# A change to a kernel

A Trainium2 kernel in Tile. Each change is traced through the code before it is run; then its result is given, and at the end why.

## The inputs

From the reference program:

~~~python
kernel_name = 'mk_conv_preact_d4_conv_nhwc192_a7f274'
~~~

The reference program's inputs, by name, type and shape:

~~~text
x: float32 [4, 64, 64, 192]
L0_conv_in_proj_w: float32 [4, 768, 192]
L0_conv_conv_w: float32 [4, 384, 4]
L0_conv_conv_b: float32 [4, 384]
L0_conv_x_proj_w: float32 [4, 44, 384]
L0_conv_dt_proj_w: float32 [4, 384, 12]
L0_conv_dt_proj_b: float32 [4, 384]
L0_conv_A_log: float32 [4, 384, 16]
L0_conv_D_skip: float32 [4, 384]
L0_conv_out_proj_w: float32 [4, 192, 384]
L0_conv_fc_w: float32 [192, 768]
L0_conv_fc_b: float32 [192]
L1_conv_in_proj_w: float32 [768, 192]
L1_conv_conv_w: float32 [384, 1, 3, 3]
L1_conv_conv_b: float32 [384]
L1_conv_x_proj_w: float32 [44, 384]
L1_conv_dt_w: float32 [384, 12]
L1_conv_dt_b: float32 [384]
L1_conv_A_logs: float32 [384, 16]
L1_conv_Ds: float32 [384]
L1_conv_ln_w: float32 [384]
L1_conv_ln_b: float32 [384]
L1_conv_out_proj_w: float32 [192, 384]
L2_conv_in_proj_w: float32 [192, 384]
L2_conv_conv_w: float32 [192, 1, 3, 3]
L2_conv_conv_b: float32 [192]
L2_conv_x_proj_w: float32 [4, 192, 44]
L2_conv_dt_w: float32 [4, 12, 192]
L2_conv_dt_b: float32 [4, 192]
L2_conv_A_logs: float32 [4, 192, 16]
L2_conv_Ds: float32 [4, 192]
L2_conv_ln_g: float32 [192]
L2_conv_ln_b: float32 [192]
L2_conv_out_w: float32 [192, 192]
L3_conv_in_proj_w: float32 [768, 192]
L3_conv_conv_w: float32 [384, 1, 3, 3]
L3_conv_conv_b: float32 [384]
L3_conv_x_proj_weight: float32 [4, 44, 384]
L3_conv_dt_projs_weight: float32 [4, 384, 12]
L3_conv_dt_projs_bias: float32 [4, 384]
L3_conv_A_logs: float32 [1536, 16]
L3_conv_Ds: float32 [1536]
L3_conv_ln_gamma: float32 [384]
L3_conv_ln_beta: float32 [384]
L3_conv_out_proj_w: float32 [192, 384]
~~~

## The kernel

This version passes the check below.

~~~python
from contextlib import ExitStack, contextmanager
import concourse.bass as bass
import concourse.tile as tile
from concourse import mybir
from concourse.masks import make_identity
F32 = mybir.dt.float32
AF = mybir.ActivationFunctionType
ALU = mybir.AluOpType
AX = mybir.AxisListType
PSUM = bass.MemoryType.PSUM
DRAM = bass.MemoryType.DRAM
NLE = "natural_log_exp_and_others"
NB, C, H, W = 4, 192, 64, 64
L = H * W
HP = 96
T = 512
NCH = L // T
R = T // W
NS = 16
DR = 12
NG = 4
NT = 2
POOL_SHORT = 2, 7
POOL_LONG = 1, 3
GN_EPS = 1e-5
LN_EPS = 1e-5
def img(ap):
    return ap.rearrange("p (h w) -> p h w", w=W)
def rows(ap):
    return ap.rearrange("p (r w) -> p r w", w=W)
class Net:
    def __init__(self, tc, d, const):
        self.tc, self.nc, self.d = tc, tc.nc, d
        self.pinned = {}
        nc = self.nc
        self.ident = const.tile([128, 128], F32, tag="ident", name="ident")
        make_identity(nc, self.ident)
        self.gmat = const.tile([HP, HP], F32, tag="gmat", name="gmat")
        nc.sync.dma_start(self.gmat, d["gmat"])
        self.mean_w = {}
        for p, n in ((128, 384), (96, 192)):
            m = const.tile([p, p], F32, tag=f"mean{n}", name=f"mean{n}")
            nc.vector.memset(m, 1.0 / n)
            self.mean_w[n] = m
    @contextmanager
    def behind(self, instructions):
        with ExitStack() as stack:
            for i in instructions:
                stack.enter_context(self.tc.issue_after(i.ins))
            yield
    def load_x(self, pool, x_src, key):
        x = pool.tile([HP, 2, L], F32, tag="x", name=f"x_{key}")
        for q in range(4):
            s = slice(q * (L // 4), (q + 1) * (L // 4))
            self.nc.sync.dma_start(x[:, :, s], x_src[:, :, s])
        return x
    def rsqrt(self, pool, out, v, shape, key):
        nc = self.nc
        t = pool.tile(shape, F32, tag="rsq", name=f"rsq_{key}")
        nc.scalar.activation(t, v, AF.Ln)
        nc.scalar.activation(out, t, AF.Exp, scale=-0.5)
        nc.vector.tensor_tensor(t, out, out, ALU.mult)
        nc.vector.tensor_tensor(t, t, v, ALU.mult)
        nc.vector.tensor_scalar(t, t, -0.5, 1.5, ALU.mult, ALU.add)
        nc.vector.tensor_tensor(out, out, t, ALU.mult)
    def stats(self, keep, pool, pp, x, key):
        nc = self.nc
        sums = pool.tile([HP, 2], F32, tag="sums", name=f"sums_{key}")
        nc.vector.tensor_reduce(sums, x, AX.X, ALU.add)
        ps = pp.tile([HP, 2], F32, tag="gps", bufs=1, name=f"gm_{key}")
        nc.tensor.matmul(ps, self.gmat, sums, start=True, stop=True)
        mean = keep.tile([HP, 2], F32, tag="mean", name=f"mean_{key}")
        nc.vector.tensor_copy(mean, ps)
        neg = pool.tile([HP, 2], F32, tag="neg", name=f"neg_{key}")
        nc.vector.tensor_scalar(neg, mean, -1.0, None, ALU.mult)
        part = pool.tile([HP, 2, 4], F32, tag="part", name=f"part_{key}")
        for k in range(2):
            for q in range(4):
                n = L // 4
                junk = pool.tile([HP, n], F32, tag="junk", bufs=2, name=f"junk_{key}{k}{q}")
                nc.scalar.activation(
                    junk, x[:, k, q * n : (q + 1) * n], AF.Square, bias=neg[:, k : k + 1],
                    accum_out=part[:, k, q : q + 1],
                )
        sq = pool.tile([HP, 2], F32, tag="sums", name=f"sq_{key}")
        nc.vector.tensor_reduce(sq, part, AX.X, ALU.add)
        ps = pp.tile([HP, 2], F32, tag="gps", bufs=1, name=f"gv_{key}")
        nc.tensor.matmul(ps, self.gmat, sq, start=True, stop=True)
        v = pool.tile([HP, 2], F32, tag="gvar", name=f"v_{key}")
        nc.vector.tensor_scalar(v, ps, GN_EPS, None, ALU.add)
        rstd = keep.tile([HP, 2], F32, tag="rstd", name=f"rstd_{key}")
        self.rsqrt(pool, rstd, v, [HP, 2], f"g{key}")
        return mean, rstd
    def normalize(self, out, x, norm):
        mean, rstd = norm
        for k in range(2):
            self.nc.vector.tensor_scalar(
                out[:, k], x[:, k], mean[:, k : k + 1], rstd[:, k : k + 1],
                ALU.subtract, ALU.mult,
            )
    def conv(self, pool, pp, xn, xc, sums, P, nb, w_u, cpack, taps, shape, interior, borders, snake, key):
        nc = self.nc
        k = len(taps)
        r0, c0 = interior
        wu = pool.tile([HP, 2, nb * P], F32, tag="wu", name=f"wu_{key}")
        nc.sync.dma_start(wu, w_u)
        cp = pool.tile([P, nb, cpack.shape[-1]], F32, tag="cp", name=f"cp_{key}")
        nc.sync.dma_start(cp, cpack)
        def silu(o, v, b):
            bias = cp[:, b, k : k + 1]
            if not snake:
                return nc.scalar.activation(o, v, AF.Silu, bias=bias)
            nc.scalar.activation(o[:, 0::2, :], v[:, 0::2, :], AF.Silu, bias=bias)
            return nc.scalar.activation(o[:, 1::2, ::-1], v[:, 1::2, :], AF.Silu, bias=bias)
        done = []
        for b in [*range(1, nb), 0]:
            pad = pool.tile([P, *shape], F32, tag="pad", bufs=nb, name=f"pad_{key}{b}")
            for sl in borders:
                nc.gpsimd.memset(pad[(slice(None), *sl)], 0.0)
            for ch in range(NCH):
                pu = pp.tile([P, T], F32, tag="pu", bufs=4, name=f"pu_{key}{b}{ch}")
                for h in range(2):
                    nc.tensor.matmul(
                        pu, wu[:, h, b * P : (b + 1) * P], xn[:, h, ch * T : (ch + 1) * T],
                        start=h == 0, stop=h == 1,
                    )
                nc.scalar.copy(pad[:, r0 + ch * R : r0 + (ch + 1) * R, c0 : c0 + W], rows(pu))
            if b:
                acc = img(sums[:, b, :])
                for i, (tr, tcol) in enumerate(taps):
                    v = pad[:, tr : tr + H, tcol : tcol + W]
                    if i == 0:
                        nc.vector.tensor_scalar(acc, v, cp[:, b, :1], None, ALU.mult)
                    else:
                        nc.vector.scalar_tensor_tensor(
                            acc, v, cp[:, b, i : i + 1], acc, ALU.mult, ALU.add
                        )
                done.append(silu(img(xc[:, b, :]), acc, b))
                continue
            diag = pool.tile([P, k, P], F32, tag="diag", name=f"dg_{key}")
            nc.vector.tensor_tensor(
                diag,
                self.ident[:P, None, :P].to_broadcast([P, k, P]),
                cp[:, b, :k, None].to_broadcast([P, k, P]),
                ALU.mult,
            )
            for ch in range(NCH):
                pc = pp.tile([P, T], F32, tag="pc", bufs=3, name=f"pc_{key}{ch}")
                for i, (tr, tcol) in enumerate(taps):
                    nc.tensor.matmul(
                        pc, diag[:, i, :],
                        pad[:, tr + ch * R : tr + (ch + 1) * R, tcol : tcol + W],
                        start=i == 0, stop=i == k - 1,
                    )
                done.append(silu(rows(xc[:, b, ch * T : (ch + 1) * T]), rows(pc), b))
        return done
    def conv1d(self, pool, pp, xn, xc, sums, w_u, cpack, cols, rev, key):
        taps = [6 - k if rev else k for k in range(4)]
        if cols:
            return self.conv(
                pool, pp, xn, xc, sums, 128, 3, w_u, cpack, [(t, 0) for t in taps], (H + 6, W), (3, 0),
                [(slice(0, 3),), (slice(H + 3, H + 6),)], False, key,
            )
        return self.conv(
            pool, pp, xn, xc, sums, 128, 3, w_u, cpack, [(0, t) for t in taps], (H, W + 6), (0, 3),
            [(slice(None), slice(0, 3)), (slice(None), slice(W + 3, W + 6))], False, key,
        )
    def conv2d(self, pool, pp, xn, xc, sums, P, nb, w_u, cpack, snake, key):
        return self.conv(
            pool, pp, xn, xc, sums, P, nb, w_u, cpack, [(i, j) for i in range(3) for j in range(3)],
            (H + 2, W + 2), (1, 1),
            [(slice(0, 1),), (slice(H + 1, H + 2),),
             (slice(1, H + 1), slice(0, 1)), (slice(1, H + 1), slice(W + 1, W + 2))],
            snake, key,
        )
    def keep(self, ins):
        engine = ins.ins.engine
        prev = self.pinned.get(engine)
        if prev is not None:
            self.tc.add_manual_dep(
                ins.ins, prev.name,
                mybir.DependencyInfo(mybir.DependencyClass.NoSync, mybir.DependencyReason.DATA),
                reason="program order",
            )
        self.pinned[engine] = ins.ins
        return ins
    def scans(self, sp, pp, dp, xc, y, P, nb, dirs, short, snake):
        nc, keep = self.nc, self.keep
        zeros = None
        if short:
            zeros = sp.tile([P, NT, R], F32, tag="zeros", bufs=1, name=f"zeros_{dirs[0][3]}")
            keep(nc.vector.memset(zeros, 0.0))
        def view(t, b, ci, cols):
            if cols:
                return img(t[:, b, :])[:, :, ci * R : (ci + 1) * R].rearrange("p h w -> p w h")
            return rows(t[:, b, ci * T : (ci + 1) * T])
        class Direction:
            pass
        def direction(i):
            w, cols, rev, key = dirs[i]
            o = Direction()
            o.cols, o.rev, o.key, o.first = cols, rev, key, i == 0
            o.xw = sp.tile([P, nb, DR + 2 * NS], F32, tag="xw", bufs=2, name=f"xw_{key}")
            keep(nc.sync.dma_start(o.xw, w["x"]))
            o.dtw = sp.tile([DR, nb * P], F32, tag="dtw", bufs=2, name=f"dtw_{key}")
            keep(nc.sync.dma_start(o.dtw, w["dt"]))
            o.vec = vec = sp.tile([P, nb, 2 + NS], F32, tag="vec", bufs=2, name=f"vec_{key}")
            keep(nc.sync.dma_start(vec, w["vec"]))
            if w.get("twice"):
                keep(nc.vector.tensor_tensor(vec[:, :, 0:1], vec[:, :, 0:1], vec[:, :, 0:1], ALU.add))
            o.A = sp.tile([P, nb, NS], F32, tag="A", bufs=2, name=f"A_{key}")
            keep(nc.scalar.activation(o.A, vec[:, :, 2:], AF.Exp))
            keep(nc.vector.tensor_scalar(o.A, o.A, -1.0, None, ALU.mult))
            o.dgD = sp.tile([P, nb, P], F32, tag="dgD", bufs=2, name=f"dgD_{key}")
            keep(nc.gpsimd.tensor_tensor(
                o.dgD,
                self.ident[:P, None, :P].to_broadcast([P, nb, P]),
                vec[:, :, 1:2].to_broadcast([P, nb, P]),
                ALU.mult,
            ))
            if not short:
                o.carry = sp.tile([P, nb, NS], F32, tag="carry", bufs=2, name=f"carry_{key}")
                keep(nc.gpsimd.memset(o.carry, 0.0))
            return o
        class Chunk:
            pass
        chunks = []
        for i in range(len(dirs)):
            for ci in range(NCH)[:: -1 if dirs[i][2] else 1]:
                c = Chunk()
                c.i, c.ci, c.key = i, ci, f"{dirs[i][3]}{ci}"
                chunks.append(c)
        def p_dir(c):
            prev = chunks[c.n - 1].o if c.n else None
            c.o = prev if prev and chunks[c.n - 1].i == c.i else direction(c.i)
            c.B, c.C, c.py = {}, {}, {}
        def p_px(c):
            c.px = pp.tile([DR + 2 * NS, T], F32, tag="pxd", bufs=1, name=f"px_{c.key}")
            for b in range(nb):
                keep(nc.tensor.matmul(
                    c.px, c.o.xw[:, b, :], view(xc, b, c.ci, c.o.cols), start=b == 0, stop=b == nb - 1
                ))
        def p_dbl(c):
            c.dbl = sp.tile([DR + 2 * NS, T], F32, tag="dbl", bufs=2, name=f"dbl_{c.key}")
            keep(nc.scalar.copy(c.dbl, c.px))
            c.bc = dp.tile([2 * NS, T], F32, tag="bc", bufs=3, name=f"bc_{c.key}")
            keep(nc.sync.dma_start(c.bc, c.dbl[DR:, :]))
            c.delta = sp.tile([P, nb, T], F32, tag="delta", bufs=2, name=f"delta_{c.key}")
        def p_pd(b):
            def f(c):
                c.pd = pp.tile([P, T], F32, tag="pxd", bufs=1, name=f"pd_{c.key}{b}")
                keep(nc.tensor.matmul(
                    c.pd, c.o.dtw[:, b * P : (b + 1) * P], c.dbl[:DR, :], start=True, stop=True
                ))
            return f
        def p_pre(b):
            def f(c):
                keep(nc.scalar.activation(c.delta[:, b, :], c.pd, AF.Identity, bias=c.o.vec[:, b, 0:1]))
            return f
        def p_softplus(c):
            keep(nc.scalar.activation(c.delta, c.delta, AF.Softplus))
        def p_du(c):
            c.du = sp.tile([P, nb, T], F32, tag="du", bufs=2, name=f"du_{c.key}")
            x = xc.rearrange("p b (h w) -> p b h w", w=W)
            if c.o.cols:
                x = x[:, :, :, c.ci * R : (c.ci + 1) * R].rearrange("p b h w -> p b w h")
            else:
                x = x[:, :, c.ci * R : (c.ci + 1) * R, :]
            du, delta = (v.rearrange("p b (r w) -> p b r w", w=W) for v in (c.du, c.delta))
            keep(nc.gpsimd.tensor_tensor(du, delta, x, ALU.mult))
        prepare = [p_dir, p_px, p_dbl]
        for b in range(nb):
            prepare += [p_pd(b), p_pre(b)]
        prepare += [p_softplus, p_du]
        def load(c, g):
            s = g * NG
            c.B[g] = sp.tile([P, NG, T], F32, tag="B", bufs=2, name=f"B_{c.key}_{g}")
            keep(nc.sync.dma_start(c.B[g], c.bc[s : s + NG, :].partition_broadcast(P)))
            c.C[g] = sp.tile([P, NG, T], F32, tag="C", bufs=2, name=f"C_{c.key}_{g}")
            keep(nc.sync.dma_start(c.C[g], c.bc[NS + s : NS + s + NG, :].partition_broadcast(P)))
        class Tile:
            pass
        per_chunk = NS // NT * nb
        share = POOL_SHORT if short else POOL_LONG
        tiles = []
        for n, c in enumerate(chunks):
            c.n = n
            for j in range(NS // NT):
                for b in range(nb):
                    t = Tile()
                    t.c, t.b, t.j, t.n0 = c, b, j, j * NT
                    t.g, t.half = t.n0 // NG, j % (NG // NT)
                    k = len(tiles)
                    t.pool_c = (k + 1) * share[0] // share[1] > k * share[0] // share[1]
                    t.key = f"{c.key}_{t.n0}{b}"
                    tiles.append(t)
        def decay(t):
            c, o = t.c, t.c.o
            t.dA = pp.tile([P, NT, T], F32, tag="dA", bufs=2, name=f"dA_{t.key}")
            for n in range(NT):
                k = t.n0 + n
                keep(nc.scalar.activation(
                    t.dA[:, n, :], c.delta[:, t.b, :], AF.Exp, scale=o.A[:, t.b, k : k + 1]
                ))
            if short:
                starts = t.dA.rearrange("p n (s w) -> p n s w", w=W)[:, :, :, W - 1 if o.rev else 0]
                keep(nc.scalar.copy(starts, zeros))
        def inflow(t):
            s = t.half * NT
            t.u = sp.tile([P, NT, T], F32, tag="u", bufs=3, name=f"u_{t.key}")
            keep(nc.gpsimd.tensor_tensor(
                t.u, t.c.du[:, t.b, None, :].to_broadcast([P, NT, T]),
                t.c.B[t.g][:, s : s + NT, :], ALU.mult,
            ))
        def scan(t):
            o = t.c.o
            t.h = t.dA
            if t.pool_c:
                t.h = sp.tile([P, NT, T], F32, tag="h", bufs=2, name=f"h_{t.key}")
            if short:
                af, uf, hf = (x.rearrange("p n t -> p (n t)") for x in (t.dA, t.u, t.h))
                if o.rev:
                    af, uf, hf = af[:, ::-1], uf[:, ::-1], hf[:, ::-1]
                keep(nc.vector.tensor_tensor_scan(hf, af, uf, 0.0, ALU.mult, ALU.add))
                return
            for n in range(NT):
                af, uf, hf = t.dA[:, n, :], t.u[:, n, :], t.h[:, n, :]
                if o.rev:
                    af, uf, hf = af[:, ::-1], uf[:, ::-1], hf[:, ::-1]
                k = t.n0 + n
                keep(nc.vector.tensor_tensor_scan(
                    hf, af, uf, o.carry[:, t.b, k : k + 1], ALU.mult, ALU.add
                ))
        def save_carry(t):
            o = t.c.o
            keep(nc.scalar.copy(
                o.carry[:, t.b, t.n0 : t.n0 + NT], t.h[:, :, 0 if o.rev else T - 1]
            ))
        def outflow(t, engine):
            s = t.half * NT
            t.cm = sp.tile([P, NT, T], F32, tag="c", bufs=3, name=f"c_{t.key}")
            keep(engine.tensor_tensor(t.cm, t.h, t.c.C[t.g][:, s : s + NT, :], ALU.mult))
        def total(t):
            c, b = t.c, t.b
            if t.j == 0:
                py = pp.tile([P, T], F32, tag=f"py{b}", bufs=1, name=f"py_{c.key}_{b}")
                c.py[b] = py
                keep(nc.tensor.matmul(
                    py, c.o.dgD[:, b, :], view(xc, b, c.ci, c.o.cols), start=True, stop=False
                ))
                if not c.o.first:
                    keep(nc.tensor.matmul(
                        py, self.ident[:P, :P], view(y, b, c.ci, c.o.cols), start=False, stop=False
                    ))
            for n in range(NT):
                keep(nc.tensor.matmul(
                    c.py[b], self.ident[:P, :P], t.cm[:, n, :], start=False, stop=t.n0 + n == NS - 1
                ))
        def store(t):
            c = t.c
            o, ps = view(y, t.b, c.ci, c.o.cols), rows(c.py[t.b])
            if snake:
                keep(nc.scalar.copy(o[:, 0::2, :], ps[:, 0::2, :]))
                keep(nc.scalar.copy(o[:, 1::2, ::-1], ps[:, 1::2, :]))
            else:
                keep(nc.scalar.copy(o, ps))
        first = chunks[0]
        for f in prepare:
            f(first)
        load(first, 0)
        at = {2 + (per_chunk - 7) * i // (len(prepare) - 1): f for i, f in enumerate(prepare)}
        assert len(at) == len(prepare)
        N = len(tiles)
        decay(tiles[0])
        inflow(tiles[0])
        inflow(tiles[1])
        late = None
        for s in range(N + 1):
            t = tiles[s] if s < N else None
            if s + 1 < N:
                decay(tiles[s + 1])
            if t:
                scan(t)
            if s + 4 < N and tiles[s + 4].b == 0 and tiles[s + 4].half == 0:
                load(tiles[s + 4].c, tiles[s + 4].g)
            if s + 2 < N:
                inflow(tiles[s + 2])
            if s and tiles[s - 1].pool_c:
                outflow(tiles[s - 1], nc.gpsimd)
            if t and not t.pool_c:
                outflow(t, nc.vector)
            if t and not short:
                save_carry(t)
            if s:
                total(tiles[s - 1])
                if tiles[s - 1].j == NS // NT - 1:
                    store(tiles[s - 1])
            if t and t.c.n + 1 < len(chunks):
                f = at.get(s - t.c.n * per_chunk)
                if f:
                    f(chunks[t.c.n + 1])
    def layernorm(self, pool, pp, y, P, nb, gamma, key):
        nc = self.nc
        ones = self.mean_w[P * nb]
        for ch in range(NCH):
            s = slice(ch * T, (ch + 1) * T)
            k = f"{key}{ch}"
            pm = pp.tile([P, T], F32, tag="pm", bufs=2, name=f"pm_{k}")
            for b in range(nb):
                nc.tensor.matmul(pm, ones, y[:, b, s], start=b == 0, stop=b == nb - 1)
            sq = pool.tile([P, nb, T], F32, tag="sq", bufs=2, name=f"sq_{k}")
            for b in range(nb):
                nc.vector.tensor_tensor(y[:, b, s], y[:, b, s], pm, ALU.subtract)
                nc.scalar.activation(sq[:, b, :], y[:, b, s], AF.Square)
            pv = pp.tile([P, T], F32, tag="pv", bufs=2, name=f"pv_{k}")
            for b in range(nb):
                nc.tensor.matmul(pv, ones, sq[:, b, :], start=b == 0, stop=b == nb - 1)
            v = pool.tile([P, T], F32, tag="v", bufs=2, name=f"v_{k}")
            nc.vector.tensor_scalar(v, pv, LN_EPS, None, ALU.add)
            r = pool.tile([P, T], F32, tag="r", bufs=2, name=f"r_{k}")
            self.rsqrt(pool, r, v, [P, T], k)
            for b in range(nb):
                nc.vector.scalar_tensor_tensor(
                    y[:, b, s], y[:, b, s], gamma[:, b, :], r, ALU.mult, ALU.mult
                )
    def gate_out(self, pool, pp, y, P, nb, wz, wo, beta, x_src, norm, acc_src, bias, dst, key):
        nc = self.nc
        for ch in range(NCH):
            s = slice(ch * T, (ch + 1) * T)
            k = f"{key}{ch}"
            x = pool.tile([HP, 2, T], F32, tag="gx", bufs=3, name=f"gx_{k}")
            nc.sync.dma_start(x, x_src[:, :, s])
            acc = x
            if acc_src is not x_src:
                acc = pool.tile([HP, 2, T], F32, tag="ga", bufs=3, name=f"ga_{k}")
                nc.sync.dma_start(acc, acc_src[:, :, s])
            xn = pool.tile([HP, 2, T], F32, tag="gn", bufs=2, name=f"gn_{k}")
            self.normalize(xn, x, norm)
            o = pool.tile([P, nb, T], F32, tag="go", bufs=2, name=f"go_{k}")
            for b in range(nb):
                pz = pp.tile([P, T], F32, tag="pz", bufs=3, name=f"pz_{k}{b}")
                for h in range(2):
                    nc.tensor.matmul(
                        pz, wz[:, h, b * P : (b + 1) * P], xn[:, h, :], start=h == 0, stop=h == 1
                    )
                z = pool.tile([P, T], F32, tag="gz", bufs=3, name=f"gz_{k}{b}")
                nc.scalar.activation(z, pz, AF.Silu)
                if beta is None:
                    nc.vector.tensor_tensor(o[:, b, :], y[:, b, s], z, ALU.mult)
                else:
                    nc.vector.scalar_tensor_tensor(
                        o[:, b, :], y[:, b, s], beta[:, b, :], z, ALU.add, ALU.mult
                    )
            res = pool.tile([HP, 2, T], F32, tag="gr", bufs=3, name=f"gr_{k}")
            for h in range(2):
                po = pp.tile([HP, T], F32, tag="po", bufs=2, name=f"po_{k}{h}")
                for b in range(nb):
                    nc.tensor.matmul(
                        po, wo[:, b, h * HP : (h + 1) * HP], o[:, b, :],
                        start=b == 0, stop=b == nb - 1,
                    )
                if bias is None:
                    nc.vector.tensor_tensor(res[:, h, :], po, acc[:, h, :], ALU.add)
                else:
                    nc.vector.scalar_tensor_tensor(
                        res[:, h, :], po, bias[:, h, :], acc[:, h, :], ALU.add, ALU.add
                    )
            nc.sync.dma_start(dst[:, :, s], res)
    def layer0(self, x_src, dst, dp):
        tc, nc, d = self.tc, self.nc, self.d
        P, nb = 128, 3
        with tc.tile_pool(name="a_keep", bufs=1) as keep:
            norm = None
            for i in range(4):
                key = f"a{i}"
                cols, rev = i >= 2, i % 2 == 1
                xc = keep.tile([P, nb, L], F32, tag="xc", name=f"xc_{key}")
                y = keep.tile([P, nb, L], F32, tag="y", name=f"y_{key}")
                with tc.tile_pool(name=f"{key}_p1", bufs=1) as pool, tc.tile_pool(
                    name=f"{key}_p1ps", bufs=1, space=PSUM
                ) as pp:
                    x = self.load_x(pool, x_src, key)
                    if norm is None:
                        nc.scalar.preload_act_table_set(NLE)
                        norm = self.stats(keep, pool, pp, x, key)
                    self.normalize(x, x, norm)
                    silu = self.conv1d(
                        pool, pp, x, xc, y,
                        d["a_in"][i].rearrange("(k p) m -> p k m", p=HP)[:, :, :384],
                        d["a_conv"][i].rearrange("(b p) k -> p b k", p=P),
                        cols, rev, key,
                    )
                with tc.tile_pool(name=f"{key}_p2", bufs=1) as sp, tc.tile_pool(
                    name=f"{key}_p2ps", bufs=1, space=PSUM
                ) as pp:
                    with self.behind(silu):
                        self.keep(nc.scalar.preload_act_table_set(NLE))
                    w = {
                        "x": d["a_x"][i].rearrange("(b p) k -> p b k", p=P),
                        "dt": d["a_dt"][i],
                        "vec": d["a_vec"][i].rearrange("(b p) k -> p b k", p=P),
                    }
                    self.scans(sp, pp, dp, xc, y, P, nb, [(w, cols, rev, key)], True, False)
                with tc.tile_pool(name=f"{key}_p3", bufs=1) as pool, tc.tile_pool(
                    name=f"{key}_p3ps", bufs=1, space=PSUM
                ) as pp:
                    wz = pool.tile([HP, 2, 384], F32, tag="wz", name=f"wz_{key}")
                    nc.sync.dma_start(
                        wz, d["a_in"][i].rearrange("(k p) m -> p k m", p=HP)[:, :, 384:]
                    )
                    ow = pool.tile([HP, 2, 384], F32, tag="ow", name=f"ow_{key}")
                    nc.sync.dma_start(ow, d["a_out"][i].rearrange("(k p) m -> p k m", p=HP))
                    part = (i + 2) % 4 * C
                    fw = pool.tile([HP, 2, C], F32, tag="fw", name=f"fw_{key}")
                    nc.sync.dma_start(
                        fw, d["a_fc"][part : part + C, :].rearrange("(k p) m -> p k m", p=HP)
                    )
                    wo = pool.tile([P, nb, C], F32, tag="wo", name=f"wo_{key}")
                    for b in range(nb):
                        pw = pp.tile([P, C], F32, tag="pw", bufs=1, name=f"pw_{key}{b}")
                        for h in range(2):
                            nc.tensor.matmul(
                                pw, ow[:, h, b * P : (b + 1) * P], fw[:, h, :],
                                start=h == 0, stop=h == 1,
                            )
                        nc.scalar.copy(wo[:, b, :], pw)
                    bias = None
                    if i == 0:
                        bias = pool.tile([HP, 2, 1], F32, tag="fcb", name=f"fcb_{key}")
                        nc.sync.dma_start(bias, d["a_fcb"].rearrange("(k p) o -> p k o", p=HP))
                    self.gate_out(
                        pool, pp, y, P, nb, wz, wo, None, x_src, norm,
                        x_src if i == 0 else dst, bias, dst, key,
                    )
    def layer(self, name, x_src, dst, dp, P, nb, dirs, snake, twice):
        tc, nc, d = self.tc, self.nc, self.d
        inner = P * nb
        cv = d[f"{name}_conv"].rearrange("(b p) k -> p b k", p=P)
        w_in = d[f"{name}_in"].rearrange("(k p) m -> p k m", p=HP)
        with tc.tile_pool(name=f"{name}_keep", bufs=1) as keep:
            xc = keep.tile([P, nb, L], F32, tag="xc", name=f"xc_{name}")
            y = keep.tile([P, nb, L], F32, tag="y", name=f"y_{name}")
            with tc.tile_pool(name=f"{name}_p1", bufs=1) as pool, tc.tile_pool(
                name=f"{name}_p1ps", bufs=1, space=PSUM
            ) as pp:
                x = self.load_x(pool, x_src, name)
                nc.scalar.preload_act_table_set(NLE)
                norm = self.stats(keep, pool, pp, x, name)
                self.normalize(x, x, norm)
                silu = self.conv2d(
                    pool, pp, x, xc, y, P, nb, w_in[:, :, :inner], cv, snake, name
                )
            with tc.tile_pool(name=f"{name}_p2", bufs=1) as sp, tc.tile_pool(
                name=f"{name}_p2ps", bufs=1, space=PSUM
            ) as pp:
                with self.behind(silu):
                    self.keep(nc.scalar.preload_act_table_set(NLE))
                jobs = []
                for k, cols, rev in dirs:
                    w = {
                        "x": d[f"{name}_x"][k].rearrange("(b p) m -> p b m", p=P),
                        "dt": d[f"{name}_dt"][k],
                        "vec": d[f"{name}_vec"][k].rearrange("(b p) m -> p b m", p=P),
                        "twice": twice,
                    }
                    jobs.append((w, cols, rev, f"{name}{k}"))
                self.scans(sp, pp, dp, xc, y, P, nb, jobs, False, snake)
            with tc.tile_pool(name=f"{name}_p3", bufs=1) as pool, tc.tile_pool(
                name=f"{name}_p3ps", bufs=1, space=PSUM
            ) as pp:
                ln = pool.tile([P, nb, 2], F32, tag="ln", name=f"ln_{name}")
                nc.sync.dma_start(ln, d[f"{name}_ln"].rearrange("(b p) k -> p b k", p=P))
                self.layernorm(pool, pp, y, P, nb, ln[:, :, 0:1], name)
            with tc.tile_pool(name=f"{name}_p4", bufs=1) as pool, tc.tile_pool(
                name=f"{name}_p4ps", bufs=1, space=PSUM
            ) as pp:
                ln = pool.tile([P, nb, 2], F32, tag="ln", name=f"lnb_{name}")
                nc.sync.dma_start(ln, d[f"{name}_ln"].rearrange("(b p) k -> p b k", p=P))
                wz = pool.tile([HP, 2, inner], F32, tag="wz", name=f"wz_{name}")
                nc.sync.dma_start(wz, w_in[:, :, inner:])
                wo = pool.tile([P, nb, C], F32, tag="wo", name=f"wo_{name}")
                nc.sync.dma_start(wo, d[f"{name}_out"].rearrange("(b p) m -> p b m", p=P))
                self.gate_out(
                    pool, pp, y, P, nb, wz, wo, ln[:, :, 1:2], x_src, norm, x_src, None, dst, name
                )
def halves(ap):
    return ap.rearrange("(k p) t -> p k t", p=HP)
def net(tc, d):
    layers = "abcd"
    with tc.tile_pool(name="const", bufs=1) as const, tc.tile_pool(
        name="xs", bufs=1, space=DRAM
    ) as xs, tc.tile_pool(name="bcs", bufs=1, space=DRAM) as dp:
        n = Net(tc, d, const)
        for im in range(NB):
            x = [halves(d["x"][im])]
            for l in range(len(layers) - 1):
                x.append(halves(xs.tile([C, L], F32, tag=f"x{l}", name=f"x{l}")))
            x.append(halves(d["out"][im]))
            four = [(0, False, False), (1, False, True), (2, True, False), (3, True, True)]
            last = [(0, False, False), (1, True, False), (2, False, True), (3, True, True)]
            for l, name in enumerate(layers):
                if name == "a":
                    n.layer0(x[l], x[l + 1], dp)
                elif name == "b":
                    n.layer("b", x[l], x[l + 1], dp, 128, 3, four[:1], True, False)
                elif name == "c":
                    n.layer("c", x[l], x[l + 1], dp, 96, 2, four, False, True)
                else:
                    n.layer("d", x[l], x[l + 1], dp, 128, 3, last, False, False)
def laid_out(v):
    import numpy as np
    def cat(*parts):
        return np.concatenate(parts, axis=-1)
    a = {k[8:]: np.asarray(x) for k, x in v.items() if k.startswith("L0_conv_")}
    b = {k[8:]: np.asarray(x) for k, x in v.items() if k.startswith("L1_conv_")}
    c = {k[8:]: np.asarray(x) for k, x in v.items() if k.startswith("L2_conv_")}
    e = {k[8:]: np.asarray(x) for k, x in v.items() if k.startswith("L3_conv_")}
    col = lambda x: x[..., None]
    group = np.arange(HP) // 6
    out = {
        "x": np.asarray(v["x"]).transpose(0, 3, 1, 2).reshape(NB, C, L),
        "gmat": ((group[:, None] == group[None, :]) / (6.0 * L)).astype(np.float32),
        "a_in": a["in_proj_w"].transpose(0, 2, 1),
        "a_conv": cat(a["conv_w"], col(a["conv_b"])),
        "a_x": a["x_proj_w"].transpose(0, 2, 1),
        "a_dt": a["dt_proj_w"].transpose(0, 2, 1),
        "a_vec": cat(col(a["dt_proj_b"]), col(a["D_skip"]), a["A_log"]),
        "a_out": a["out_proj_w"],
        "a_fc": a["fc_w"].T,
        "a_fcb": col(a["fc_b"]),
        "b_in": b["in_proj_w"].T,
        "b_conv": cat(b["conv_w"].reshape(384, 9), col(b["conv_b"])),
        "b_x": b["x_proj_w"].T[None],
        "b_dt": b["dt_w"].T[None],
        "b_vec": cat(col(b["dt_b"]), col(b["Ds"]), b["A_logs"])[None],
        "b_ln": cat(col(b["ln_w"]), col(b["ln_b"])),
        "b_out": b["out_proj_w"].T,
        "c_in": c["in_proj_w"],
        "c_conv": cat(c["conv_w"].reshape(192, 9), col(c["conv_b"])),
        "c_x": c["x_proj_w"],
        "c_dt": c["dt_w"],
        "c_vec": cat(col(c["dt_b"]), col(c["Ds"]), c["A_logs"]),
        "c_ln": cat(col(c["ln_g"]), col(c["ln_b"])),
        "c_out": c["out_w"],
        "d_in": e["in_proj_w"].T,
        "d_conv": cat(e["conv_w"].reshape(384, 9), col(e["conv_b"])),
        "d_x": e["x_proj_weight"].transpose(0, 2, 1),
        "d_dt": e["dt_projs_weight"].transpose(0, 2, 1),
        "d_vec": cat(
            col(e["dt_projs_bias"]), col(e["Ds"].reshape(4, 384)), e["A_logs"].reshape(4, 384, 16)
        ),
        "d_ln": cat(col(e["ln_gamma"]), col(e["ln_beta"])),
        "d_out": e["out_proj_w"].T,
    }
    return {k: np.ascontiguousarray(x) for k, x in out.items()}
def kernel(**inputs):
    import concourse.bacc as bacc
    import numpy as np
    from concourse.bass_utils import run_bass_kernel_spmd
    nc = bacc.Bacc("TRN2", target_bir_lowering=False, num_devices=1)
    arrays, d = {}, {}
    for name, a in laid_out(inputs).items():
        arrays[f"in_{name}"] = a
        d[name] = nc.dram_tensor(
            f"in_{name}", a.shape, mybir.dt.from_np(a.dtype), kind="ExternalInput"
        ).ap()
    d["out"] = nc.dram_tensor("out", (NB, C, L), F32, kind="ExternalOutput").ap()
    with tile.TileContext(nc) as tc:
        net(tc, d)
    r = run_bass_kernel_spmd(nc, [arrays], core_ids=[0])
    out = r.results[0]["out"].reshape(NB, C, H, W).transpose(0, 2, 3, 1)
    return np.ascontiguousarray(out)
~~~

## The check

Each version is built for the chip and then run in the instruction-level simulator with its race detector on. The run must end, and the outputs must be finite and agree with the reference within bounds. A version can fail by a data race, a semaphore race, a deadlock, NaN or inf, wrong values, a read of memory that it has not written, or a refusal by the build. The simulator fills memory that was never written with NaN and refuses most reads of bytes that still belong to an earlier tile. Tile gives a tile its slot at its first write; tiles of one tag take their slots in the order in which the code first writes them, while other ready work may be reordered; a deadlock over slots is found when the kernel is built.

## Change 1, to the kernel above

~~~diff
--- before.py
+++ after.py
@@ -204,14 +204,17 @@
             keep(nc.sync.dma_start(o.xw, w["x"]))
             o.dtw = sp.tile([DR, nb * P], F32, tag="dtw", bufs=2, name=f"dtw_{key}")
             keep(nc.sync.dma_start(o.dtw, w["dt"]))
-            o.vec = vec = sp.tile([P, nb, 2 + NS], F32, tag="vec", bufs=2, name=f"vec_{key}")
-            keep(nc.sync.dma_start(vec, w["vec"]))
+            o.vec = sp.tile([P, nb, 2 + NS], F32, tag="vec", bufs=2, name=f"vec_{key}")
+            keep(nc.sync.dma_start(o.vec, w["vec"]))
+            return o
+        def constants(o, w):
+            key, vec = o.key, o.vec
             if w.get("twice"):
                 keep(nc.vector.tensor_tensor(vec[:, :, 0:1], vec[:, :, 0:1], vec[:, :, 0:1], ALU.add))
             o.A = sp.tile([P, nb, NS], F32, tag="A", bufs=2, name=f"A_{key}")
             keep(nc.scalar.activation(o.A, vec[:, :, 2:], AF.Exp))
-            keep(nc.vector.tensor_scalar(o.A, o.A, -1.0, None, ALU.mult))
-            o.dgD = sp.tile([P, nb, P], F32, tag="dgD", bufs=2, name=f"dgD_{key}")
+            keep(nc.gpsimd.tensor_scalar(o.A, o.A, -1.0, None, ALU.mult))
+            o.dgD = sp.tile([P, nb, P], F32, tag="dgD", bufs=1, name=f"dgD_{key}")
             keep(nc.gpsimd.tensor_tensor(
                 o.dgD,
                 self.ident[:P, None, :P].to_broadcast([P, nb, P]),
@@ -221,7 +224,6 @@
             if not short:
                 o.carry = sp.tile([P, nb, NS], F32, tag="carry", bufs=2, name=f"carry_{key}")
                 keep(nc.gpsimd.memset(o.carry, 0.0))
-            return o
         class Chunk:
             pass
         chunks = []
@@ -232,23 +234,32 @@
                 chunks.append(c)
         def p_dir(c):
             prev = chunks[c.n - 1].o if c.n else None
-            c.o = prev if prev and chunks[c.n - 1].i == c.i else direction(c.i)
+            c.new = not prev or chunks[c.n - 1].i != c.i
+            c.o = direction(c.i) if c.new else prev
             c.B, c.C, c.py = {}, {}, {}
+            c.sums = [0] * nb
+        def p_const(c):
+            if c.new:
+                constants(c.o, dirs[c.i][0])
+        def bank(n, b, shape, name):
+            return pp.tile(shape, F32, tag=f"bank{(b - n) % (nb + 1)}", bufs=1, name=name)
+        def spare(c, shape, name):
+            return bank(max(c.n - 1, 0), nb, shape, name)
         def p_px(c):
-            c.px = pp.tile([DR + 2 * NS, T], F32, tag="pxd", bufs=1, name=f"px_{c.key}")
+            c.px = spare(c, [DR + 2 * NS, T], f"px_{c.key}")
             for b in range(nb):
                 keep(nc.tensor.matmul(
                     c.px, c.o.xw[:, b, :], view(xc, b, c.ci, c.o.cols), start=b == 0, stop=b == nb - 1
                 ))
         def p_dbl(c):
-            c.dbl = sp.tile([DR + 2 * NS, T], F32, tag="dbl", bufs=2, name=f"dbl_{c.key}")
+            c.dbl = sp.tile([DR + 2 * NS, T], F32, tag="dbl", bufs=1, name=f"dbl_{c.key}")
             keep(nc.scalar.copy(c.dbl, c.px))
             c.bc = dp.tile([2 * NS, T], F32, tag="bc", bufs=3, name=f"bc_{c.key}")
             keep(nc.sync.dma_start(c.bc, c.dbl[DR:, :]))
             c.delta = sp.tile([P, nb, T], F32, tag="delta", bufs=2, name=f"delta_{c.key}")
         def p_pd(b):
             def f(c):
-                c.pd = pp.tile([P, T], F32, tag="pxd", bufs=1, name=f"pd_{c.key}{b}")
+                c.pd = spare(c, [P, T], f"pd_{c.key}{b}")
                 keep(nc.tensor.matmul(
                     c.pd, c.o.dtw[:, b * P : (b + 1) * P], c.dbl[:DR, :], start=True, stop=True
                 ))
@@ -268,21 +279,25 @@
                 x = x[:, :, c.ci * R : (c.ci + 1) * R, :]
             du, delta = (v.rearrange("p b (r w) -> p b r w", w=W) for v in (c.du, c.delta))
             keep(nc.gpsimd.tensor_tensor(du, delta, x, ALU.mult))
-        prepare = [p_dir, p_px, p_dbl]
+        prepare = [p_dir, p_px, p_dbl, p_const]
         for b in range(nb):
             prepare += [p_pd(b), p_pre(b)]
         prepare += [p_softplus, p_du]
-        def load(c, g):
-            s = g * NG
+        def load_B(t):
+            c, g = t.c, t.g
             c.B[g] = sp.tile([P, NG, T], F32, tag="B", bufs=2, name=f"B_{c.key}_{g}")
-            keep(nc.sync.dma_start(c.B[g], c.bc[s : s + NG, :].partition_broadcast(P)))
+            keep(nc.sync.dma_start(c.B[g], c.bc[g * NG : (g + 1) * NG, :].partition_broadcast(P)))
+        def load_C(t):
+            c, g = t.c, t.g
             c.C[g] = sp.tile([P, NG, T], F32, tag="C", bufs=2, name=f"C_{c.key}_{g}")
-            keep(nc.sync.dma_start(c.C[g], c.bc[NS + s : NS + s + NG, :].partition_broadcast(P)))
+            keep(nc.sync.dma_start(
+                c.C[g], c.bc[NS + g * NG : NS + (g + 1) * NG, :].partition_broadcast(P)
+            ))
         class Tile:
             pass
         per_chunk = NS // NT * nb
         share = POOL_SHORT if short else POOL_LONG
-        tiles = []
+        tiles, due = [], 0
         for n, c in enumerate(chunks):
             c.n = n
             for j in range(NS // NT):
@@ -290,8 +305,9 @@
                     t = Tile()
                     t.c, t.b, t.j, t.n0 = c, b, j, j * NT
                     t.g, t.half = t.n0 // NG, j % (NG // NT)
-                    k = len(tiles)
-                    t.pool_c = (k + 1) * share[0] // share[1] > k * share[0] // share[1]
+                    t.starts = b == 0 and t.half == 0
+                    t.pool_c = j + 1 < NS // NT and due >= share[1]
+                    due += share[0] - (share[1] if t.pool_c else 0)
                     t.key = f"{c.key}_{t.n0}{b}"
                     tiles.append(t)
         def decay(t):
@@ -307,7 +323,7 @@
                 keep(nc.scalar.copy(starts, zeros))
         def inflow(t):
             s = t.half * NT
-            t.u = sp.tile([P, NT, T], F32, tag="u", bufs=3, name=f"u_{t.key}")
+            t.u = sp.tile([P, NT, T], F32, tag="u", bufs=4, name=f"u_{t.key}")
             keep(nc.gpsimd.tensor_tensor(
                 t.u, t.c.du[:, t.b, None, :].to_broadcast([P, NT, T]),
                 t.c.B[t.g][:, s : s + NT, :], ALU.mult,
@@ -338,13 +354,15 @@
             ))
         def outflow(t, engine):
             s = t.half * NT
-            t.cm = sp.tile([P, NT, T], F32, tag="c", bufs=3, name=f"c_{t.key}")
+            t.cm = sp.tile(
+                [P, NT, T], F32, tag="cp" if t.pool_c else "c", bufs=2 if t.pool_c else 3,
+                name=f"c_{t.key}",
+            )
             keep(engine.tensor_tensor(t.cm, t.h, t.c.C[t.g][:, s : s + NT, :], ALU.mult))
         def total(t):
             c, b = t.c, t.b
-            if t.j == 0:
-                py = pp.tile([P, T], F32, tag=f"py{b}", bufs=1, name=f"py_{c.key}_{b}")
-                c.py[b] = py
+            if c.sums[b] == 0:
+                py = c.py[b] = bank(c.n, b, [P, T], f"py_{c.key}_{b}")
                 keep(nc.tensor.matmul(
                     py, c.o.dgD[:, b, :], view(xc, b, c.ci, c.o.cols), start=True, stop=False
                 ))
@@ -353,8 +371,9 @@
                         py, self.ident[:P, :P], view(y, b, c.ci, c.o.cols), start=False, stop=False
                     ))
             for n in range(NT):
+                c.sums[b] += 1
                 keep(nc.tensor.matmul(
-                    c.py[b], self.ident[:P, :P], t.cm[:, n, :], start=False, stop=t.n0 + n == NS - 1
+                    c.py[b], self.ident[:P, :P], t.cm[:, n, :], start=False, stop=c.sums[b] == NS
                 ))
         def store(t):
             c = t.c
@@ -367,34 +386,42 @@
         first = chunks[0]
         for f in prepare:
             f(first)
-        load(first, 0)
-        at = {2 + (per_chunk - 7) * i // (len(prepare) - 1): f for i, f in enumerate(prepare)}
+        for t in tiles[:5]:
+            if t.starts:
+                load_B(t)
+        for t in tiles[:2]:
+            if t.starts:
+                load_C(t)
+        at = {2 + (per_chunk - (8 if nb > 2 else 6)) * i // (len(prepare) - 1): f for i, f in enumerate(prepare)}
         assert len(at) == len(prepare)
         N = len(tiles)
         decay(tiles[0])
-        inflow(tiles[0])
-        inflow(tiles[1])
-        late = None
-        for s in range(N + 1):
+        for t in tiles[:3]:
+            inflow(t)
+        for s in range(N + 4):
             t = tiles[s] if s < N else None
             if s + 1 < N:
                 decay(tiles[s + 1])
             if t:
                 scan(t)
-            if s + 4 < N and tiles[s + 4].b == 0 and tiles[s + 4].half == 0:
-                load(tiles[s + 4].c, tiles[s + 4].g)
-            if s + 2 < N:
-                inflow(tiles[s + 2])
-            if s and tiles[s - 1].pool_c:
+            if s + 5 < N and tiles[s + 5].starts:
+                load_B(tiles[s + 5])
+            if s + 2 < N and tiles[s + 2].starts:
+                load_C(tiles[s + 2])
+            if s + 3 < N:
+                inflow(tiles[s + 3])
+            if 0 < s <= N and tiles[s - 1].pool_c:
                 outflow(tiles[s - 1], nc.gpsimd)
             if t and not t.pool_c:
                 outflow(t, nc.vector)
             if t and not short:
                 save_carry(t)
-            if s:
+            if 3 <= s < N + 3 and tiles[s - 3].j == NS // NT - 1:
+                store(tiles[s - 3])
+            if 0 < s <= N and not tiles[s - 1].pool_c:
                 total(tiles[s - 1])
-                if tiles[s - 1].j == NS // NT - 1:
-                    store(tiles[s - 1])
+            if 3 <= s < N + 3 and tiles[s - 3].pool_c:
+                total(tiles[s - 3])
             if t and t.c.n + 1 < len(chunks):
                 f = at.get(s - t.c.n * per_chunk)
                 if f:
~~~

### Trace

1. Hunks in order.
- `direction` is split; `constants` holds the `twice` add, `A`, `dgD`, `carry`. The `A` negation moves to gpsimd (SBUF); tag `dgD` goes from bufs 2 to 1.
- `return o` moves up.
- `p_dir` gains `c.new`, `c.sums`; new `p_const`, `bank`, `spare`; `px` leaves tag `pxd` for `bank{..}`; `dbl` goes from bufs 2 to 1.
- `pd` uses `spare`.
- `prepare` gains `p_const`; `load` splits into `load_B` and `load_C`; `pool_c` comes from `due`, never at j = 7.
- `u` goes from bufs 3 to 4.
- `cm` of pool tiles gets tag `cp`, bufs 2; `py` uses `bank(c.n, b)`; `stop` follows `c.sums`.
- The loop gets new lookaheads, a new `at`, `store` and pool `total` delayed to s-3, and range N+4.

2. The `at` map. For nb = 3: per_chunk 24, 12 steps, offset 2 + 16i//11 = 2, 3, 4, 6, 7, 9, 10, 12, 13, 15, 16, 18. That gives p_dir 2, p_px 3, p_dbl 4, p_const 6, last p_pre 15, p_du 18. For nb = 2: per_chunk 16, 10 steps, 2 + 10i//9 = 2 to 10, then 12. That gives p_dir 2, p_px 3, p_dbl 4, p_const 5, p_du 12. All offsets are distinct, so the assert holds.

3. Are names set before their first use? `inflow(tiles[s + 3])` reaches the next chunk at offset 21 (nb 3) or 13 (nb 2), after p_du at 18 or 12. `load_B(tiles[s + 5])` reaches it at 19 or 11, after p_dbl at 4. The prologue `tiles[:5]` holds tile 0 for nb 3 (starts at 0, 6, ...) and tiles 0 and 4 for nb 2; the loop begins at tile 5. `twice` is applied in p_const, before p_pre(0) at 9 or 7 reads `vec[:, b, 0:1]`. Every read has its writer earlier.

4. PSUM space. `dA` is 2 bufs x 2 banks = 4 banks; the `bank` tags are nb+1 = 4 banks. The total of 8 fits. The negation on gpsimd touches only SBUF. Pool tiles still scan into SBUF `h`, so gpsimd never reads PSUM.

5. Bank rotation, nb = 3. Chunk n uses (b-n)%4 for `py`; `spare` for chunk n+1 uses (3-n)%4, the free one. Chunk n+1 `py0` takes (-n-1)%4, the same bank, first written after p_pre(2) at 15. That bank was `py2` of chunk n-1, tile 23, stored at s-3, which is offset 2 of chunk n; p_px comes at offset 3. Chunk n+1 `py1` takes chunk n's `py0` bank: store of tile 21 at s = 24, first total at s = 26 or later. `py2` takes `py1`'s bank: store at 25, total at 27. For nb = 2 the stores fall at offsets 1 and 2, p_px at 3, `py1` at 2 or later. Each release precedes the next taker in program order.

6. Does `store` see the whole sum? j = 7 tiles are never pool tiles, so their total is at s+1. A j = 6 pool tile k totals at k+3. For nb 3 that is k <= 20, done by s = 23 against the store of tile k+3 at k+6. For nb 2 the total is at k+3 and the store at k+5. `start=True` sits on whichever total is issued first, by `c.sums[b] == 0`. The accumulation is complete.

7. Slots `u`, `c`, `cp`, `h`, `B`, `C`, `dbl`. `inflow(s+3)` follows `scan(s)`, leaving three live `u` of four. With `due`, pool tiles lie at least two apart (after a j = 7 run, due 5: pool, 3, pool, 1 would be adjacent). The check for POOL_LONG shows due can reach 5 after three forced skips, giving pool tiles k and k+1. The `cp` writes are at k+1 and k+2, and the next pool tile is at least k+4, written at k+5, after total(k) at k+3. Two slots suffice. `h` of k is released by the outflow at k+1. For nb 2, B of group g+2 loads at start-5; group g's last inflow is tile start-5, issued at start-8. C of g+2 loads at start-2; group g's last outflow is at start-4. `dbl` is read by offset 13 and retaken a chunk later. None of these close a cycle.

8. SBUF, nb = 3, per partition. `xc` + `y` take 96 KiB. The scan pool holds `delta` 12, `du` 12, `B` 16, `C` 16, `u` 16, `h` 8, `c` 12, `cp` 8, `dbl` 2, `dtw` 3, `dgD` 1.5 and small tiles of about 2.4, which is about 109 KiB. Constants take about 1.8. In bytes: 98304 + 102400 + 2048 + 3072 + 1536 + (1056 + 448 + 384 + 384) + (512 + 384 + 512 + 384) + about 64 = 211488. The Trainium skill, "SBUF — State Buffer", gives about 208 KiB usable, 212992 bytes. It fits by about 1.5 KiB, narrowly.

9. `dgD` with one slot, several directions (layers c and d; a and b have one direction per call). For the last chunk of direction 0, p_const of direction 1 writes a new `dgD`:
`keep(nc.gpsimd.tensor_tensor(o.dgD, ...` at offset 5 (layer c) or 6 (layer d). It needs the old tile released, so all readers must be done. The old tile's readers are `matmul(py, c.o.dgD[:, b, :], ...)` in the first total of each block. For nb 2 the first total of block b is tile b, at b+1 or, if pool, at b+3 <= 4. It may be pre-empted by an earlier total, never delayed. The latest case is offset 4, below 5. For nb 3 tile 2 totals at offset 5 at the latest, below 6. All readers of the old `dgD` precede the new write in program order. No later chunk uses the old direction. The slot frees, and the new tile's first reader is in the next chunk.

10. `y` across directions. In layer c, direction 1 (reverse) starts at ci = 7, the chunk direction 0 just finished. `total` reads `view(y, b, ...)` when `not c.o.first`. Is the store of that block issued before? For nb = 2, offsets counted in the new chunk: store of b0 (tile 14) at s = 17, offset 1; store of b1 (tile 15) at offset 2. total(tile 0, b0) is at offset 1 or later, and `store(tiles[s - 3])` stands above `total(tiles[s - 1])` in the body. total(tile 1, b1) is at offset 2 or later, again after the store. For nb = 3, the stores are at offsets 0, 1, 2 and the totals at 1, 2, 3 or later. Column views read only block b, so the same order covers them. Tile orders the read after the write. In step 5 `py1` at offset 2 takes `py0`'s bank, stored at 1.

11. Tail. The last store is at s = N+2, within `range(N + 4)`. `carry` and `A` keep two slots; direction i+2 is written long after direction i ends.

12. Weighing. No slot cycle, stale read or illegal operand was found. The riskiest new access is the read of `y` at a direction change for nb = 2, closed by `store(tiles[s - 3])` standing before `total(tiles[s - 1])`. Next is the single `dgD` slot, closed by p_const at offset 5 or 6. The SBUF margin of about 1.5 KiB is the residual risk of a build refusal. The forecast is a pass.

Verdict before the run: it passes the check (chance of passing: 77 in 100).

### Result

The version passed the check. It also gave the right result on a Trainium2 chip.

## Why change 1 passed

A near version was refused by the build:

~~~text
ValueError: Not enough space for pool "b_p2" with 110.25 kb per partition, max_allocated=0 in MemoryType.SB. There was 110.03125 kb per partition left
  Pool allocated at kernel.py:580
  line 696, in kernel: net(tc, d)
  line 617, in net: with tc.tile_pool(name="const", bufs=1) as const, tc.tile_pool(
~~~

From that version to this one:

~~~diff
--- before.py
+++ after.py
@@ -215,5 +215,5 @@
             keep(nc.scalar.activation(o.A, vec[:, :, 2:], AF.Exp))
             keep(nc.gpsimd.tensor_scalar(o.A, o.A, -1.0, None, ALU.mult))
-            o.dgD = sp.tile([P, nb, P], F32, tag="dgD", bufs=2, name=f"dgD_{key}")
+            o.dgD = sp.tile([P, nb, P], F32, tag="dgD", bufs=1, name=f"dgD_{key}")
             keep(nc.gpsimd.tensor_tensor(
                 o.dgD,
@@ -417,10 +417,10 @@
             if t and not short:
                 save_carry(t)
+            if 3 <= s < N + 3 and tiles[s - 3].j == NS // NT - 1:
+                store(tiles[s - 3])
             if 0 < s <= N and not tiles[s - 1].pool_c:
                 total(tiles[s - 1])
-            if 3 < s < N + 3 and tiles[s - 3].pool_c:
+            if 3 <= s < N + 3 and tiles[s - 3].pool_c:
                 total(tiles[s - 3])
-            if 3 <= s < N + 3 and tiles[s - 3].j == NS // NT - 1:
-                store(tiles[s - 3])
             if t and t.c.n + 1 < len(chunks):
                 f = at.get(s - t.c.n * per_chunk)
~~~

The tightest place was SBUF space in the nb = 3 scan pool. The change adds one `u` slot (4 KiB) and tag `cp` (8 KiB). It gives back 2 KiB with `dbl` at bufs=1 and 1.5 KiB with `tag="dgD", bufs=1`. The rule comes from the message: a pool must fit in what is left per partition.

The near version keeps `bufs=2` on `dgD`. A `[P, nb, P]` F32 slot is 3 x 128 x 4 = 1536 bytes. The tags then sum to 110.25 KiB: `delta` 12, `du` 12, `B` 16, `C` 16, `u` 16, `h` 8, `c` 12, `cp` 8, `dbl` 2, `dtw` 3, `dgD` 3, and 2.25 for `xw`, `vec`, `A`, `carry` padded to 32 bytes. That matches "110.25 kb" against "110.03125 kb" left for `b_p2`. With one slot the pool is 108.75 KiB, 1312 bytes under. The earlier kernel also had `bufs=2` there, but its pool was 10 KiB smaller than the near version's. Layer a has no `carry` (384 bytes) and adds `zeros` (64 bytes), 109.9375 KiB in all, which likely let `a0_p2` fit first.

One slot is enough because `p_const` stands at offset 6 (5 for nb = 2). The old `dgD`'s last reader, the first `total` of each block, is issued by offset 5 (4).

The trace in hindsight. Step 8 decided it, with step 9 clearing the single `dgD` slot. The message settles the space doubt: 1312 bytes spare.

- Step 3: "p_pre(0) at 9 or 7": nb = 2 gives 2 + 50//9 = 7, which stands.
- Step 4: "`bank` tags are nb+1 = 4" holds for nb = 3; nb = 2 has 3.
- Step 7: "at least two apart" is false; adjacent pool tiles occur, as the step then found.
- Step 7: "next pool tile is at least k+4" is false; so is "due can reach 5 after three forced skips". With `POOL_LONG` and nb = 3, `due` is 3 at tile 21 and 6 after the three skips, then runs 6, 4, 2, 3, giving pool tiles k, k+1 and k+3. Two `cp` slots still suffice: the third write is at k+4, after total(k) at k+3.
- Step 8: 1056 for `xw` is unpadded; 1088 + 448 + 384 + 384 = 2304. The margin is 1312 bytes, not about 1.5 KiB. Its limit rested on the skill's approximate 208 KiB.

To carry over. When a change adds slots or tags to an SBUF pool near the limit, add up every tag as bytes times bufs for the largest layer. Where a tag drops to one slot to make room, check that the old tile's last reader is issued before the new tile's first write.
